# Moving the Mamba skip term and output add from the Vector engine to the Scalar and GpSimd engines, with a staging tile and new semaphores

A Trainium2 kernel in raw Bass, reviewed for correctness before it was run.

## The reference

~~~python
import numpy as np
import jax
import jax.numpy as jnp
def _softmax(x, axis=-1):
    return jax.nn.softmax(x, axis=axis)
def _gelu(x):
    return jax.nn.gelu(x, approximate=True)
def _silu(x):
    return jax.nn.silu(x)
def _sigmoid(x):
    return jax.nn.sigmoid(x)
def _layernorm(x, axis=-1, eps=1e-5):
    m = jnp.mean(x, axis=axis, keepdims=True)
    v = jnp.var(x, axis=axis, keepdims=True)
    return (x - m) / jnp.sqrt(v + eps)
def _scatter_add(tgt, idx, src, axis=0):
    return tgt.at[idx].add(src)
def _segment_sum(src, seg, n):
    return jax.ops.segment_sum(src, seg, n)
kernel_name = 'mk_conv_preact_d2_conv_nhwc96_ab3936'
def setup_inputs(seed: int = 0):
    np.random.seed(seed)
    _w = jnp.asarray
    def _rec_inputs():
        import jax
        import jax.numpy as jnp
        _gk = jax.random.key(seed)
        x = -0.0001538 + 1 * jax.random.normal(jax.random.fold_in(_gk, 1), (16, 64, 64, 96), jnp.float32)
        return x
    x = _rec_inputs()
    def _L0_conv_setup():
        import jax, jax.numpy as jnp
        import numpy as np
        UP = 2
        def _rect_1d(N, cutoff, edge_val):
            lo = int(N * cutoff // 2)
            hi = int(N - lo)
            r = np.ones(N, dtype=np.float32)
            r[lo + 1:hi] = 0.0
            if cutoff * N % 2 == 0:
                r[lo] = edge_val
                r[hi] = edge_val
            return r
        def _rect_mask_rfft(N, cutoff, edge_val):
            r = _rect_1d(N, cutoff, edge_val)
            m = r[:, None] * r[None, :]
            return jnp.asarray(m[:, :N // 2 + 1])
        def _upsample_rfft(x):
            B, C, H, W = x.shape
            z = jnp.zeros((B, C, H, UP, W, UP), x.dtype)
            z = z.at[:, :, :, 0, :, 0].set(x)
            xu = z.reshape(B, C, H * UP, W * UP)
            mask = _rect_mask_rfft(W * UP, 1.0 / UP, 1.0)
            xf = jnp.fft.rfft2(xu) * (UP * UP) * mask
            return jnp.fft.irfft2(xf, s=(H * UP, W * UP)).astype(x.dtype)
        def _lpf_rfft(x, cutoff=0.5):
            H, W = (x.shape[-2], x.shape[-1])
            mask = _rect_mask_rfft(W, cutoff, 0.5)
            xf = jnp.fft.rfft2(x) * mask
            return jnp.fft.irfft2(xf, s=(H, W)).astype(x.dtype)
        key = jax.random.key(seed)
        ks = jax.random.split(key, 6)
        B, H, W, dim = (16, 64, 64, 96)
        hidden = 4 * dim
        x = jax.random.normal(ks[0], (B, H, W, dim), jnp.float32)
        W1 = jax.random.normal(ks[1], (hidden, dim), jnp.float32) * 0.02
        b1 = jnp.zeros((hidden,), jnp.float32)
        W2 = jax.random.normal(ks[2], (dim, hidden), jnp.float32) * 0.02
        b2 = jnp.zeros((dim,), jnp.float32)
        init_coef = jnp.asarray([0.0169394634313126, 0.5, 0.3078363963999393], jnp.float32)
        coef = jnp.tile(init_coef[None, :], (hidden, 1))
        return {'x': x, 'W1': W1, 'b1': b1, 'W2': W2, 'b2': b2, 'coef': coef}
    _L0_conv_all = _L0_conv_setup()
    _L0_conv_in = {k: v for k, v in _L0_conv_all.items() if k in ('W1', 'b1', 'W2', 'b2', 'coef', )}
    del _L0_conv_all
    def _L1_conv_setup():
        import jax, jax.numpy as jnp
        import numpy as np
        def _mamba(u, W_in, conv_w, conv_b, W_x, W_dt, b_dt, A_log, D, W_out):
            Bsz, L, _ = u.shape
            d_inner, d_conv = conv_w.shape
            dt_rank = W_dt.shape[1]
            d_state = A_log.shape[1]
            xz = jnp.einsum('blc,ec->ble', u, W_in)
            xs, z = jnp.split(xz, 2, axis=-1)
            xp = jnp.pad(xs, ((0, 0), (d_conv - 1, 0), (0, 0)))
            xc = sum((xp[:, k:k + L, :] * conv_w[:, k] for k in range(d_conv))) + conv_b
            xc = jax.nn.silu(xc)
            dbc = jnp.einsum('bld,ed->ble', xc, W_x)
            dt = dbc[..., :dt_rank]
            Bm = dbc[..., dt_rank:dt_rank + d_state]
            Cm = dbc[..., dt_rank + d_state:]
            delta = jax.nn.softplus(jnp.einsum('blr,dr->bld', dt, W_dt) + b_dt)
            A = -jnp.exp(A_log)
            dA = jnp.exp(delta[..., None] * A)
            dBu = delta[..., None] * Bm[:, :, None, :] * xc[..., None]
            def step(h, inp):
                dA_t, dBu_t, C_t = inp
                h = dA_t * h + dBu_t
                y = jnp.einsum('bdn,bn->bd', h, C_t)
                return (h, y)
            h0 = jnp.zeros((Bsz, d_inner, d_state), u.dtype)
            _, ys = jax.lax.scan(step, h0, (jnp.swapaxes(dA, 0, 1), jnp.swapaxes(dBu, 0, 1), jnp.swapaxes(Cm, 0, 1)))
            y = jnp.swapaxes(ys, 0, 1) + xc * D
            y = y * jax.nn.silu(z)
            return jnp.einsum('bld,cd->blc', y, W_out)
        key = jax.random.key(seed)
        ks = jax.random.split(key, 8)
        B, H, W, d_model = (2, 96, 96, 96)
        d_state, d_conv, expand = (16, 3, 2)
        d_inner = expand * d_model
        dt_rank = -(-d_model // 16)
        x = jax.random.normal(ks[0], (B, H, W, d_model), jnp.float32)
        W_in = jax.random.normal(ks[1], (2 * d_inner, d_model), jnp.float32) * d_model ** (-0.5)
        conv_w = jax.random.normal(ks[2], (d_inner, d_conv), jnp.float32) * d_conv ** (-0.5)
        conv_b = jnp.zeros((d_inner,), jnp.float32)
        W_x = jax.random.normal(ks[3], (dt_rank + 2 * d_state, d_inner), jnp.float32) * d_inner ** (-0.5)
        W_dt = jax.random.normal(ks[4], (d_inner, dt_rank), jnp.float32) * dt_rank ** (-0.5)
        b_dt = jnp.log(jnp.expm1(jnp.full((d_inner,), 0.01, jnp.float32)))
        A_log = jnp.log(jnp.broadcast_to(jnp.arange(1, d_state + 1, dtype=jnp.float32), (d_inner, d_state)))
        D = jnp.ones((d_inner,), jnp.float32)
        W_out = jax.random.normal(ks[5], (d_model, d_inner), jnp.float32) * d_inner ** (-0.5)
        return {'x': x, 'W_in': W_in, 'conv_w': conv_w, 'conv_b': conv_b, 'W_x': W_x, 'W_dt': W_dt, 'b_dt': b_dt, 'A_log': A_log, 'D': D, 'W_out': W_out}
    _L1_conv_all = _L1_conv_setup()
    _L1_conv_in = {k: v for k, v in _L1_conv_all.items() if k in ('W_in', 'conv_w', 'conv_b', 'W_x', 'W_dt', 'b_dt', 'A_log', 'D', 'W_out', )}
    del _L1_conv_all
    return {
        "x": x,
        "L0_conv_W1": _L0_conv_in["W1"],
        "L0_conv_b1": _L0_conv_in["b1"],
        "L0_conv_W2": _L0_conv_in["W2"],
        "L0_conv_b2": _L0_conv_in["b2"],
        "L0_conv_coef": _L0_conv_in["coef"],
        "L1_conv_W_in": _L1_conv_in["W_in"],
        "L1_conv_conv_w": _L1_conv_in["conv_w"],
        "L1_conv_conv_b": _L1_conv_in["conv_b"],
        "L1_conv_W_x": _L1_conv_in["W_x"],
        "L1_conv_W_dt": _L1_conv_in["W_dt"],
        "L1_conv_b_dt": _L1_conv_in["b_dt"],
        "L1_conv_A_log": _L1_conv_in["A_log"],
        "L1_conv_D": _L1_conv_in["D"],
        "L1_conv_W_out": _L1_conv_in["W_out"],
    }
def reference(x, L0_conv_W1, L0_conv_b1, L0_conv_W2, L0_conv_b2, L0_conv_coef, L1_conv_W_in, L1_conv_conv_w, L1_conv_conv_b, L1_conv_W_x, L1_conv_W_dt, L1_conv_b_dt, L1_conv_A_log, L1_conv_D, L1_conv_W_out):
    import jax
    import jax.numpy as jnp
    def _L0_conv_ref(x, W1, b1, W2, b2, coef):
        import jax, jax.numpy as jnp
        import numpy as np
        UP = 2
        def _rect_1d(N, cutoff, edge_val):
            lo = int(N * cutoff // 2)
            hi = int(N - lo)
            r = np.ones(N, dtype=np.float32)
            r[lo + 1:hi] = 0.0
            if cutoff * N % 2 == 0:
                r[lo] = edge_val
                r[hi] = edge_val
            return r
        def _rect_mask_rfft(N, cutoff, edge_val):
            r = _rect_1d(N, cutoff, edge_val)
            m = r[:, None] * r[None, :]
            return jnp.asarray(m[:, :N // 2 + 1])
        def _upsample_rfft(x):
            B, C, H, W = x.shape
            z = jnp.zeros((B, C, H, UP, W, UP), x.dtype)
            z = z.at[:, :, :, 0, :, 0].set(x)
            xu = z.reshape(B, C, H * UP, W * UP)
            mask = _rect_mask_rfft(W * UP, 1.0 / UP, 1.0)
            xf = jnp.fft.rfft2(xu) * (UP * UP) * mask
            return jnp.fft.irfft2(xf, s=(H * UP, W * UP)).astype(x.dtype)
        def _lpf_rfft(x, cutoff=0.5):
            H, W = (x.shape[-2], x.shape[-1])
            mask = _rect_mask_rfft(W, cutoff, 0.5)
            xf = jnp.fft.rfft2(x) * mask
            return jnp.fft.irfft2(xf, s=(H, W)).astype(x.dtype)
        xc = jnp.transpose(x, (0, 3, 1, 2))
        xu = _upsample_rfft(xc)
        h = jnp.transpose(xu, (0, 2, 3, 1))
        h = h @ W1.T + b1
        h = coef[:, 0] + coef[:, 1] * h + coef[:, 2] * (h * h)
        h = h @ W2.T + b2
        hc = jnp.transpose(h, (0, 3, 1, 2))
        hl = _lpf_rfft(hc, cutoff=0.5)
        out = hl[:, :, ::2, ::2]
        return jnp.transpose(out, (0, 2, 3, 1))
    def _L1_conv_ref(x, W_in, conv_w, conv_b, W_x, W_dt, b_dt, A_log, D, W_out):
        import jax, jax.numpy as jnp
        import numpy as np
        def _mamba(u, W_in, conv_w, conv_b, W_x, W_dt, b_dt, A_log, D, W_out):
            Bsz, L, _ = u.shape
            d_inner, d_conv = conv_w.shape
            dt_rank = W_dt.shape[1]
            d_state = A_log.shape[1]
            xz = jnp.einsum('blc,ec->ble', u, W_in)
            xs, z = jnp.split(xz, 2, axis=-1)
            xp = jnp.pad(xs, ((0, 0), (d_conv - 1, 0), (0, 0)))
            xc = sum((xp[:, k:k + L, :] * conv_w[:, k] for k in range(d_conv))) + conv_b
            xc = jax.nn.silu(xc)
            dbc = jnp.einsum('bld,ed->ble', xc, W_x)
            dt = dbc[..., :dt_rank]
            Bm = dbc[..., dt_rank:dt_rank + d_state]
            Cm = dbc[..., dt_rank + d_state:]
            delta = jax.nn.softplus(jnp.einsum('blr,dr->bld', dt, W_dt) + b_dt)
            A = -jnp.exp(A_log)
            dA = jnp.exp(delta[..., None] * A)
            dBu = delta[..., None] * Bm[:, :, None, :] * xc[..., None]
            def step(h, inp):
                dA_t, dBu_t, C_t = inp
                h = dA_t * h + dBu_t
                y = jnp.einsum('bdn,bn->bd', h, C_t)
                return (h, y)
            h0 = jnp.zeros((Bsz, d_inner, d_state), u.dtype)
            _, ys = jax.lax.scan(step, h0, (jnp.swapaxes(dA, 0, 1), jnp.swapaxes(dBu, 0, 1), jnp.swapaxes(Cm, 0, 1)))
            y = jnp.swapaxes(ys, 0, 1) + xc * D
            y = y * jax.nn.silu(z)
            return jnp.einsum('bld,cd->blc', y, W_out)
        B, H, W, C = x.shape
        y = _mamba(x.reshape(B, H * W, C), W_in, conv_w, conv_b, W_x, W_dt, b_dt, A_log, D, W_out)
        return y.reshape(B, H, W, C)
    def _gn(v, G=32, eps=1e-5):
        B_, H_, W_, C_ = v.shape
        g = v.reshape(B_, H_, W_, G, C_ // G)
        m = jnp.mean(g, axis=(1, 2, 4), keepdims=True)
        s = jnp.var(g, axis=(1, 2, 4), keepdims=True)
        return ((g - m) / jnp.sqrt(s + eps)).reshape(v.shape)
    def _ln_c(v, eps=1e-6):
        m = jnp.mean(v, axis=-1, keepdims=True)
        s = jnp.var(v, axis=-1, keepdims=True)
        return (v - m) / jnp.sqrt(s + eps)
    def _ln_t(v, eps=1e-5):
        m = jnp.mean(v, axis=-1, keepdims=True)
        s = jnp.var(v, axis=-1, keepdims=True)
        return (v - m) / jnp.sqrt(s + eps)
    def _to_tokens(v):
        B_, H_, W_, C_ = v.shape
        return v.reshape(B_, H_ * W_, C_)
    def _from_tokens(t, like):
        return t.reshape(like.shape)
    x = x + _L0_conv_ref(_gn(x), L0_conv_W1, L0_conv_b1, L0_conv_W2, L0_conv_b2, L0_conv_coef)
    x = x + _L1_conv_ref(_gn(x), L1_conv_W_in, L1_conv_conv_w, L1_conv_conv_b, L1_conv_W_x, L1_conv_W_dt, L1_conv_b_dt, L1_conv_A_log, L1_conv_D, L1_conv_W_out)
    return x
_drawn_inputs = setup_inputs
def setup_inputs(seed=0):
    import zlib
    import numpy as np
    out = dict(_drawn_inputs(seed))
    spreads = {'L0_conv_b1': (0.0, 0.342),
     'L0_conv_b2': (0.0, 0.1),
     'L1_conv_conv_b': (0.0, 0.1),
     'L1_conv_b_dt': (-4.600166320800781, 0.6),
     'L1_conv_D': (1.0, 0.2)}
    factors = {}
    for name, (base, spread) in spreads.items():
        noise = np.random.default_rng([zlib.crc32(name.encode()), seed]).standard_normal(out[name].shape)
        drawn = base * np.exp(spread * noise) if base else spread * noise
        out[name] = jnp.asarray(drawn.astype(out[name].dtype))
    for name, factor in factors.items():
        out[name] = (out[name] * factor).astype(out[name].dtype)
    return out
~~~

## The kernel before

This version passed the check below.

Parts that the change does not touch are left out, as marked.

~~~python
from contextlib import ExitStack
import numpy as np
import concourse.bass as bass
from concourse import mybir
F32 = mybir.dt.float32
BF16 = mybir.dt.bfloat16
ALU = mybir.AluOpType
ACT = mybir.ActivationFunctionType
NS, HH, WW, C = 16, 64, 64, 96
L = HH * WW
GROUP = 3
HID = 384
NF = HID // 128
GW, GH = 100, 98
NB = GW // 4
BC = 4 * GH
DI, DSTATE, RANK = 192, 16, 6
T = 512
NC8 = L // T
NJ, NQ = DI // 32, DSTATE // 4
NU = NJ * NQ
NG = NU // 3
NHC, NAV, NHS = 6, 8, 6
XB_H = 8
LEAD = 2
RING = 3
BATCH = 8
AT = {
    "pe": dict(pb=1, red=5),
    "act": dict(xn=8, mid=23, batch=BATCH + 6),
    "dve": dict(y0=15, y1=3),
    "pool": dict(u=23, bc=(16, 21), gate=4),
    "sp": dict(rd=(1, 2, 3, 5), ru=(6, 8, 10, 12), cs=(15, 16, 17, 18), dl=20, du=4, x1=21, out=14),
}
LAG = {"pe": 0, "act": 6, "dve": 3, "pool": 2, "sp": 1}
UNRINGED = ("SLD", "WLD", "DLD")
BATCHED = ("X", "Z", "DBC", "DT")
def s_steps():
    out = []
    for b in range(HH // XB_H):
        out += [("ST", b), ("SA", b), ("SB", b)]
    return out
def w_steps():
    out = []
    for b in range(NB + 3):
        if b < NB:
            out.append(("W_up", b))
        if 1 <= b <= NB:
            out += [("W_f", b - 1, f) for f in range(NF)]
        if b >= 3 and (b % 2 == 0 or b == NB + 2):
            out.append(("W_dn", (b - 3) // 2))
        if 2 <= b <= NB + 1:
# ... lines 53 to 56 left out
W_HEAD = 62
OFFSET = {"S": 2, "D": 1}
def even(steps, lo, hi):
    free = [p for p in range(lo, hi + 1) if not BATCH <= p % NU < BATCH + 2]
    return [(free[i * len(free) // len(steps)], st) for i, st in enumerate(steps)]
def mamba_rows(k, z_only=False):
    at = k * NU + BATCH
    x = [] if z_only else [("X", k, 0), ("X", k, 1)]
    rows = [(at, st) for st in x + [("Z", k, 0)]] + [(at + 1, ("Z", k, 1))]
    return rows + ([] if z_only else [(at + 5, ("DBC", k)), (at + 9, ("DT", k, 0)), (at + 9, ("DT", k, 1))])
def stage_rows(s, w_head, w_tail, d):
    rows, w = [], w_steps()
# ... lines 69 to 105 left out
def build(nc, A):
    ctx = ExitStack()
    with ctx:
        def sb(name, shape, dt=F32):
            return ctx.enter_context(nc.sbuf_tensor(name, shape, dt))
        def ps(name, shape):
            return ctx.enter_context(nc.psum_tensor(name, shape, F32))
        def sem(name):
            return ctx.enter_context(nc.semaphore(name))
        t1_d = nc.dram_tensor("t1_scratch", [NS, GW, HH * C], F32, kind="Internal").ap()
        v2_d = nc.dram_tensor("v2_scratch", [NS, HH, GW, C], F32, kind="Internal").ap()
        xt_d = nc.dram_tensor("xt_scratch", [NS, C, L], F32, kind="Internal").ap()
        x1_d = nc.dram_tensor("x1_scratch", [NS, C, L], F32, kind="Internal").ap()
        dl_d = nc.dram_tensor("delta_scratch", [2, DI, T], F32, kind="Internal").ap()
        du_d = nc.dram_tensor("deltax_scratch", [2, DI, T], F32, kind="Internal").ap()
        dc_d = nc.dram_tensor("c_scratch", [2, DSTATE, T], F32, kind="Internal").ap()
# ... lines 122 to 173 left out
        x1o = sb("x1o", [C, T])
        xn = sb("xn", [C, 2, T + 2])
        xcs = sb("xcs", [C, 4, 2, T])
        zs = sb("zs", [C, 2, 2, T])
        dlt = sb("dlt", [C, 2, T])
        dbc = sb("dbc", [128, T])
        bc3 = sb("bc3", [C, 4, T], BF16)
        rep_d = sb("rep_d", [128, 2, NJ, T])
        rep_u = sb("rep_u", [128, 2, NJ, T])
        cs = sb("cs", [128, 2, NQ, T])
        av = sb("av", [128, NAV, T])
        hs = sb("hs", [128, NHS, T])
        hc = sb("hc", [128, NHC, T])
        w2t = hc[:, 0, 0:NF * C].rearrange("p (f c) -> p f c", f=NF)
        cwb = hs[0:C, 0:2, :].rearrange("p a b -> p (a b)")[:, 0:2 * C * 3]
        winx = hs[0:C, 2, 0:DI]
        sels = hs[0:C, 5, :]
        coef = hs[:, 3, 0:3 * NF].rearrange("p (f k) -> p f k", f=NF)
        fcst = hs[:, 4, 0:NF]
        state = sb("state", [128, NG, 3])
        zero_state = sb("zero_state", [128, 1])
        os_ = sb("os_", [128, 4, C])
        cb = ps("cb", [128, RING, 512])
        b3 = ps("b3", [128, 3, 512])
        pb = ps("pb", [128, 512])
        py = ps("py", [128, 512])
        ld_w = sem("ld_w")
        sp_passed = sem("sp_passed")
        zset = sem("zset")
        setup_v = sem("setup_v")
        setup_a = sem("setup_a")
        pe_conv = sem("pe_conv")
        cb_free = [sem(f"cb_free{i}") for i in range(RING)]
        xb_ld = [sem("xb_ld0"), sem("xb_ld1")]
        t1_st = sem("t1_st")
        t1_ld = [sem("t1_ld0"), sem("t1_ld1")]
        v2_st = [sem("v2_st0"), sem("v2_st1")]
        rr_ld = [sem("rr_ld0"), sem("rr_ld1")]
# ... lines 212 to 224 left out
        act_xn = sem("act_xn")
        pool_u = sem("pool_u")
        pool_bc = sem("pool_bc")
        act_mid = sem("act_mid")
        act_hi = sem("act_hi")
        dl_st = sem("dl_st")
        du_st = sem("du_st")
        dc_st = sem("dc_st")
        rd_ld = [sem("rd_ld0"), sem("rd_ld1")]
        ru_ld = [sem("ru_ld0"), sem("ru_ld1")]
        cs_ld = [sem("cs_ld0"), sem("cs_ld1")]
        pe_b = sem("pe_b")
        act_a = sem("act_a")
        dve_bu = sem("dve_bu")
        dve_h = sem("dve_h")
        pool_st = sem("pool_st")
        pool_hc = sem("pool_hc")
        pe_red = sem("pe_red")
        dve_y = sem("dve_y")
        pool_y = sem("pool_y")
        out_st = sem("out_st")
        xtok = A["x"].rearrange("s h w c -> s (h w) c")
        otok = A["out"].rearrange("s h w c -> s (h w) c")
        def tok(ap, s, t0_, n):
            v = ap[bass.ds(s, 1), t0_:t0_ + n, :].rearrange("o t c -> (o t) c")
            return v.rearrange("(i p) c -> p i c", p=128)
        loads = [
            (up_w[:, :, :], A["up_w"]), (up_h[:, :], A["up_h"]), (dn_h[:, :], A["dn_h"]),
            (dn_w[:, :], A["dn_w"]), (ident[:, :], A["ident"]), (gavg[:, :], A["gavg"]),
            (w1t[:, :], A["W1T"]), (w2t[:, :, :], A["W2T"].rearrange("(f p) c -> p f c", p=128)),
            (g2[:, 0, :, 0:C], A["W1"].rearrange("(f p) c -> p f c", p=128)),
            (b1t[:, :], A["b1"]),
            (coef[:, :, :], A["coef"].rearrange("(f p) k -> p f k", p=128)),
            (b2t[:, :], A["b2"].rearrange("(c o) -> c o", o=1)),
            (winx, A["WinT"][:, 0:DI]), (winz[:, :], A["WinT"][:, DI:2 * DI]),
            (wo[:, :, :], A["WoT"].rearrange("(t p) e -> p t e", p=C)),
            (nega[:, :, :], A["A_lay"]),
            (dskip[:, :], A["D"]),
            (sels, A["sel"][:, 0:NQ * 128]),
            (rsel[:, :], A["rsel"]),
            (cwb, A["conv_w"].rearrange("p t k -> (p t k)").partition_broadcast(C)), (tapb[:, :], A["conv_b"]),
# ... lines 266 to 271 left out
        N_FREE = len(loads) - 2
        HEAD = w_steps()[:W_HEAD] + [("WLD", 0), ("WG", 0)]
        SETUP_STEPS = 3
        N_SETUP = 12
        BEFORE = [alone([("SLD", 0)] + s_steps() + [("SG1", 0), ("SG2", 0)]),
                  alone([("WLD", 0), ("WG", 0)] + w_steps(), [("SLD", 0)] + s_steps()),
                  alone([("DLD", 0), ("DG", 0)] + d_steps() + [("DG1", 0), ("DG2", 0)], head_before()), plan_before()]
        FIRST, FULL, TAIL, LAST = [plan_of(kind) for kind in ("first", "full", "tail", "last")]
        LOOPS = NS - 2
        def ringed(plan):
            return sum(st[0] not in UNRINGED for _, st in plan)
        UF = ringed(FULL)
        starts = [SETUP_STEPS]
# ... lines 285 to 289 left out
        class Steps:
            def __init__(self, plan, base, thirds, s, prev=None, whole_w=False):
                self.plan, self.base, self.thirds, self.s, self.prev = plan, base, thirds, s, prev
                self.whole_w = whole_w
# ... lines 294 to 307 left out
            def freed_all(self, steps):
                last = [max([i for i in steps if i % RING == p], default=None) for p in range(RING)]
                return [(cb_free[p], self.freed(i)) for p, i in enumerate(last) if i is not None]
        def run(when, unit_fn, step_fn, a_fn, c_fn):
            def iteration(st, chunks, units, last=False):
                todo = list(st.plan)
# ... lines 314 to 342 left out
        def _(sp):
# ... lines 344 to 359 left out
            def load_xt(d, k):
                src = xt_d[bass.ds(d, 1), :, k * T:(k + 1) * T].rearrange("o c t -> (o c) t")
                sp.dma_start(xt[:, k % 2], src).then_inc(xt_ld[k % 2], 16)
            def step(st, key):
                name, b = key[:2]
                if name in BATCHED or name in ("OUT", "PAD"):
# ... lines 366 to 437 left out
            def load_x1o(s, k):
                src = x1_d[bass.ds(s, 1), :, k * T:(k + 1) * T].rearrange("o c t -> (o c) t")
                sp.dma_start(x1o[:, :], src).then_inc(x1o_ld, 16)
            def a_part(st, k, n):
                s2, k2 = ahead(st.s, k)
                G2 = s2 * NC8 + k2
# ... lines 444 to 457 left out
            def c_part(st, k, n):
                G = st.s * NC8 + k
                at = AT["sp"]
                if not ((G < -1 or G + 1 >= NS * NC8)):
                    p = (k + 1) % 2
                    if n == at["du"]:
                        sp.wait_ge(pool_u, count(pool_u, G + 2))
                        sp.sem_inc(sp_passed, 1)
                        sp.dma_start(du_d[p].rearrange("(t p) f -> p t f", p=C), dlt[:, :, :]).then_inc(du_st, 16)
# ... lines 467 to 471 left out
                    if n == at["ru"][0]:
                        sp.wait_ge(du_st, count(du_st, (G + 2) * 16))
                        sp.sem_inc(sp_passed, 1)
                        sp.wait_ge(dve_bu, count(dve_bu, G * NG))
                        sp.sem_inc(sp_passed, 1)
                    if n == at["cs"][0]:
# ... lines 478 to 500 left out
            run(lambda row: row[0] + LAG["sp"], lambda s, k, n: None, step, a_part, c_part)
            sp.wait_ge(out_st, count(out_st, NS * NC8 * 16))
            sp.sem_inc(sp_passed, 1)
            sp.wait_ge(xt_st, count(xt_st, NS * 128))
            sp.sem_inc(sp_passed, 1)
            for p in range(2):
                for ld in (rd_ld, ru_ld, cs_ld):
                    sp.wait_ge(ld[p], count(ld[p], NS * NC8 // 2 * 64))
                    sp.sem_inc(sp_passed, 1)
        @block.tensor
        def _(pe):
# ... lines 512 to 521 left out
            pe.wait_ge(setup_a, count(setup_a, 2))
            def step(st, key):
                if key[0] in UNRINGED:
                    return
# ... lines 526 to 552 left out
                elif name in ("SG1", "DG1"):
                    v = int(name == "DG1")
                    pe.wait_ge(dve_d if v else dve_s, count(dve_d if v else dve_s, x * (5 if v else 4) + 1 + v))
                    mm = pe.matmul(bank[0:C, 0:1], gavg[:, :], mv[:, v, 0:1], start=True, stop=True)
                elif name in ("SG2", "DG2"):
                    v = int(name == "DG2")
                    pe.wait_ge(dve_d if v else dve_s, count(dve_d if v else dve_s, x * (5 if v else 4) + 3 + v))
                    mm = pe.matmul(bank[0:C, 0:1], gavg[:, :], vv[:, v:v + 1], start=True, stop=True)
                elif name == "WG":
# ... lines 562 to 591 left out
                elif name in ("D_lo", "D_hi"):
                    hf = int(name == "D_hi")
                    m = 2 * b + hf
                    if hf == 0:
                        pe.wait_ge(xt_ld[b % 2], count(xt_ld[b % 2], x * 64 + (b // 2 + 1) * 16))
                    pe.wait_ge(rr_ld[m % 2], count(rr_ld[m % 2], x * 128 + (m // 2 + 1) * 16))
                    o = bank[0:C, 0:4 * 96].rearrange("c (h w) -> c h w", h=4)
                    pe.matmul(o[:, :, 0:WW], wtot[:, :],
                              xt[:, b % 2, hf * 256:hf * 256 + 256].rearrange("c (h w) -> c h w", h=4),
                              start=True, stop=False, skip_group_check=True)
                    for j in range(4):
# ... lines 603 to 605 left out
            def batched(st, key, bank):
                name, k = key[:2]
                s2, k2 = ahead(st.s, k)
                G2 = s2 * NC8 + k2
                if name == "X":
                    t = key[2]
                    pe.wait_ge(act_xn, count(act_xn, G2 * 2 + 2))
                    for tap in range(3):
                        mm = pe.matmul(bank[0:C, :], wtap[:, tap, t, :], xn[:, k2 % 2, tap:tap + T],
                                       start=(tap == 0), stop=(tap == 2))
                    return mm
                if name == "Z":
                    t = key[2]
                    return pe.matmul(bank[0:C, :], winz[:, C * t:C * t + C], xn[:, (k + 1) % 2, 2:T + 2],
                                     start=True, stop=True)
                if name == "DBC":
                    for t in range(2):
                        mm = pe.matmul(bank[:, :], wx[:, t, :], xcs[:, k2 % 4, t, :], start=(t == 0), stop=(t == 1))
                    return mm
                t = key[2]
                rows = slice(32 + 64 * t, 32 + 64 * t + RANK)
                return pe.matmul(bank[0:C, :], wdt[rows, C * t:C * t + C], dbc[rows, :], start=True, stop=True)
            def out(st, k, bank):
                G = st.s * NC8 + k
                p = (k - 1) % 4
                pe.wait_ge(pool_y, count(pool_y, G))
                pe.wait_ge(x1o_ld, count(x1o_ld, G * 16))
                for b in range(4):
                    tb = slice(128 * b, 128 * b + 128)
                    o = bank[:, C * b:C * b + C]
                    for t in range(2):
                        pe.matmul(o, xcs[:, p, t, tb], wo[:, t, :], start=(t == 0), stop=False)
                    mm = pe.matmul(o, x1o[:, tb], ident[0:C, 0:C], start=False, stop=True)
                return mm
            def spread_b(G, k, g):
                if g == 0:
                    pe.wait_ge(pool_bc, count(pool_bc, G * 2 + 2))
                pe.wait_ge(dve_bu, count(dve_bu, G * NG + g))
                pe.matmul(pb[:, :], selb[:, g % NQ, :], bc3[:, k % 4, :], start=True, stop=True).then_inc(pe_b, 1)
            def reduce(s, k, g):
                G = s * NC8 + k
                hf, q = g // NQ, g % NQ
                pe.wait_ge(pool_hc, count(pool_hc, G * NU + 3 * g + 3))
                if q == 0:
                    pe.wait_ge(dve_y, count(dve_y, G * 2 + hf))
                for j in range(3):
                    mm = pe.matmul(py[32 * j:32 * j + 32, :], rsel[:, :], hc[:, (3 * g + j) % NHC, :],
                                   start=(q == 0), stop=(q == NQ - 1), skip_group_check=True)
                mm.then_inc(pe_red, 1)
            def unit(s, k, n):
                G = s * NC8 + k
                if G == 0 and n == 0:
                    spread_b(G, k, 0)
                if n % 3 == AT["pe"]["pb"]:
                    if n // 3 + 1 < NG:
                        spread_b(G, k, n // 3 + 1)
                    elif not (G + 1 == NS * NC8):
                        spread_b(G + 1, k + 1, 0)
                if n % 3 == AT["pe"]["red"] % 3 and n >= AT["pe"]["red"]:
                    reduce(s, k, (n - AT["pe"]["red"]) // 3)
            def c_part(st, k, n):
                G = st.s * NC8 + k
                late = n + NU - AT["pe"]["red"]
                if late < NU and late % 3 == 0 and not (G < 1):
                    reduce(st.s + (k - 1) // NC8, (k - 1) % NC8, late // 3)
            run(lambda row: row[0], unit, step, lambda st, k, n: None, c_part)
        @block.scalar
        def _(act):
            act.wait_ge(ld_w, count(ld_w, 16 * len(loads)))
            act.activation(nega[:, :, :], nega[:, :, :], ACT.Exp).then_inc(setup_a, 1)
            act.activation(selb[:, :, :].rearrange("p q m -> p (q m)"), sels, ACT.Copy).then_inc(setup_a, 1)
            act.wait_ge(setup_v, count(setup_v, N_SETUP))
            def step(st, key):
                if key[0] in UNRINGED or key[0] in ("PAD", "SG1", "SG2", "WG", "DG", "DG1", "DG2"):
                    return
                name, b = key[:2]
# ... lines 682 to 687 left out
                if name == "OUT":
                    G = st.s * NC8 + b
                    act.wait_ge(out_st, count(out_st, (G - 1) * 16))
                    act.wait_ge(pe_conv, st.done(i))
                    act.activation(os_[:, :, :].rearrange("p b c -> p (b c)"), bank[:, 0:4 * C], ACT.Copy).then_inc(fr, 1)
                    return
                x = st.sample(key)
# ... lines 695 to 709 left out
                elif name == "ST":
                    act.wait_ge(xt_st, count(xt_st, x * 128 + b * 16))
                    act.wait_ge(xs_bn, count(xs_bn, x * 8 + b))
                    out, src = xs[:, :], bank[0:C, :]
                if out is not None:
                    act.wait_ge(pe_conv, st.done(i))
                    act.activation(out, src, ACT.Copy).then_inc(fr, 1)
                elif name == "W_f":
                    f = key[2]
                    act.wait_ge(pe_conv, st.done(i))
                    if b == 0 and f == 0:
                        w = st.find(("WG", 0), key)
                        act.wait_ge(cb_free[w % RING], st.freed(w))
                    act.activation(g2[:, b % 2, f, :], bank[:, 0:BC], ACT.Square, bias=b1a[:, f:f + 1]).then_inc(fr, 1)
                elif name in ("D_lo", "D_hi"):
                    hf = int(name == "D_hi")
                    act.wait_ge(pe_conv, st.done(i))
                    if b == 0:
# ... lines 728 to 730 left out
                    act.wait_ge(x1_bn, count(x1_bn, x * 8 + b - 1))
                    act.activation(x1s[:, b % 2, 256 * hf:256 * hf + 256].rearrange("c (h w) -> c h w", h=4),
                                   bank[0:C, 0:384].rearrange("c (h w) -> c h w", h=4)[:, :, 0:WW],
                                   ACT.Identity, bias=cst[:, 0:1]).then_inc(fr, 1)
            def batched(st, key, i):
                name, k = key[:2]
                s2, k2 = ahead(st.s, k)
                G2 = s2 * NC8 + k2
                bank = cb[0:C, i % RING, :]
                full = cb[:, i % RING, :]
                fr = cb_free[i % RING]
                if name == "X":
                    t = key[2]
                    act.wait_ge(pe_conv, st.done(i))
                    act.activation(xcs[:, k2 % 4, t, :], bank, ACT.Silu, bias=tapb[:, t:t + 1]).then_inc(fr, 1)
                elif name == "Z":
                    t = key[2]
                    act.wait_ge(pool_y, count(pool_y, G2 - LEAD))
                    act.wait_ge(pe_conv, st.done(i))
                    act.activation(zs[:, (k + 1) % 2, t, :], bank, ACT.Silu).then_inc(fr, 1)
                elif name == "DBC":
                    act.wait_ge(dc_st, count(dc_st, G2 * 16))
                    act.wait_ge(pe_conv, st.done(i))
                    act.wait_ge(pool_bc, count(pool_bc, G2 * 2))
                    act.activation(bc3[0:DSTATE, k2 % 4, :], full[0:DSTATE, :], ACT.Copy).then_inc(act_hi, 1)
                    act.activation(dbc[:, :], full, ACT.Copy).then_inc(fr, 1)
                else:
                    t = key[2]
                    act.wait_ge(du_st, count(du_st, G2 * 16))
                    act.wait_ge(pe_conv, st.done(i))
                    act.activation(dlt[:, t, :], bank, ACT.Softplus, bias=bdt[:, t:t + 1]).then_inc(fr, 1)
            def unit(s, k, n):
                G = s * NC8 + k
                j = 3 * (n // 12) + n % 3
                q = n // 3 % NQ
                if n == 0:
                    act.wait_ge(rd_ld[k % 2], count(rd_ld[k % 2], s * (4 * 64) + (k // 2 + 1) * 64))
                act.wait_ge(dve_h, count(dve_h, G * NU + n + 1 - NAV))
                act.activation(av[:, n % NAV, :], rep_d[:, k % 2, j, :], ACT.Exp, scale=nega[:, q, j:j + 1])\
                    .then_inc(act_a, 1)
            def a_part(st, k, n):
                if n == AT["act"]["mid"]:
                    s2, k2 = ahead(st.s, k)
                    act.wait_ge(pool_bc, count(pool_bc, (s2 * NC8 + k2) * 2 + 1))
                    act.activation(bc3[64:64 + DSTATE, k2 % 4, :], dbc[64:64 + DSTATE, :], ACT.Copy).then_inc(act_mid, 1)
                if n != AT["act"]["xn"]:
                    return
                s2, k2 = ahead(st.s, k)
                G2 = s2 * NC8 + k2
                if k2 == 0:
                    act.wait_ge(dve_d, count(dve_d, s2 * 5 + 5))
                    act.wait_ge(pool_d, count(pool_d, s2 + 1))
                    act.activation(gna[:, :], gn1[:, :], ACT.Copy).then_inc(act_gn, 1)
                    act.wait_ge(act_gn, count(act_gn, s2 + 1))
                act.wait_ge(act_xn, count(act_xn, G2 * 2))
                act.activation(xn[:, k2 % 2, 0:2], zero2[:, :] if k2 == 0 else xn[:, (k2 - 1) % 2, T:T + 2], ACT.Copy)\
                    .then_inc(act_xn, 1)
                act.wait_ge(x1c_ld, count(x1c_ld, (G2 + 1) * 16))
                act.activation(xn[:, k2 % 2, 2:T + 2], x1c[:, :], ACT.Identity,
                               bias=gna[:, 1:2], scale=gna[:, 0:1]).then_inc(act_xn, 1)
            def when(row):
                if row[1][0] in ("X", "Z"):
                    return row[1][1] * NU + AT["act"]["batch"]
                return row[0] + LAG["act"]
            run(when, unit, step, a_part, lambda st, k, n: None)
        @block.vector
        def _(dve):
            dve.memset(wx[:, :, :], 0.0).then_inc(zset, 1)
            dve.memset(bc3[:, :, :], 0.0).then_inc(zset, 1)
            dve.memset(mhalf[:, :], -0.5)
            dve.memset(zero_state[:, :], 0.0)
            dve.memset(zero2[:, :], 0.0).then_inc(zset, 1)
            dve.wait_ge(ld_w, count(ld_w, 16 * len(loads)))
            n_set = [0]
            def setup(ins):
                n_set[0] += 1
                ins.then_inc(setup_v, 1)
                dve.wait_ge(setup_v, count(setup_v, n_set[0]))
            for f in range(NF):
                setup(dve.tensor_scalar(g2[:, 1, f, 0:C], w2t[:, f, :], coef[:, f, 1:2], None, ALU.mult))
            setup(dve.tensor_tensor(fcst[:, :], b1t[:, :], coef[:, :, 1], ALU.mult))
            setup(dve.tensor_tensor(fcst[:, :], fcst[:, :], coef[:, :, 0], ALU.add))
            for f in range(NF):
                setup(dve.tensor_scalar(w2c[:, f, :], w2t[:, f, :], coef[:, f, 2:3], None, ALU.mult))
            for tap in range(3):
                setup(dve.tensor_tensor(wtap[:, tap, :, :], winx.rearrange("c (t p) -> c t p", t=2),
                                        cwb.rearrange("c (p t k) -> c k t p", t=2, k=3)[:, tap], ALU.mult))
            dve.wait_ge(setup_a, count(setup_a, 2))
            setup(dve.tensor_scalar(nega[:, :, :], nega[:, :, :], -1.0, None, ALU.mult))
            dve.wait_ge(pe_conv, count(pe_conv, 3))
            dve.tensor_copy(wlin[:, :], cb[0:C, 0, 0:C]).then_inc(cb_free[0], 1)
            dve.tensor_tensor(cbase[:, :], cb[0:C, 1, 0:1], b2t[:, :], ALU.add).then_inc(cb_free[1], 1)
            dve.tensor_copy(spare[:, 2:3], cb[0:C, 2, 0:1]).then_inc(cb_free[2], 1)
            assert n_set[0] == N_SETUP
            def step(st, key):
                name, b = key[:2]
                if name in ("SLD", "WLD") or name in BATCHED or name == "OUT":
                    return
                if name == "DLD":
                    x = st.sample(key)
                    dve.wait_ge(dve_w, count(dve_w, x * 2 + 2))
                    dve.scalar_tensor_tensor(out=wtot[:, :], in0=wlin[:, :], scalar=gnd[:, 0:1], in1=ident[0:C, 0:C],
                                             op0=ALU.mult, op1=ALU.add).then_inc(dve_d, 1)
                    return
                i = st.at[key]
# ... lines 836 to 849 left out
                elif name in ("SG1", "DG1"):
# ... lines 851 to 857 left out
                    dve.scalar_tensor_tensor(out=vv[:, v:v + 1], in0=dm[:, v:v + 1], scalar=dm[:, v:v + 1],
                                             in1=mv[:, v, 1:2], op0=ALU.mult, op1=ALU.add).then_inc(sm, 1)
                elif name in ("SG2", "DG2"):
                    v = int(name == "DG2")
                    sm, pl, gn = (dve_d, pool_d, gn1) if v else (dve_s, pool_s, gnx)
                    dve.wait_ge(pe_conv, st.done(i))
                    dve.tensor_scalar(ve[:, v:v + 1], bank[0:C, 0:1], 1e-5, None, ALU.add).then_inc(fr, 1)
                    dve.wait_ge(pl, count(pl, x + 1))
                    dve.scalar_tensor_tensor(out=gn[:, 1:2], in0=mg[:, v:v + 1], scalar=-1.0, in1=gn[:, 0:1],
                                             op0=ALU.mult, op1=ALU.mult).then_inc(sm, 1)
                elif name == "WG":
                    dve.wait_ge(dve_s, count(dve_s, x * 4 + 4))
                    dve.wait_ge(pe_conv, st.done(i))
                    dve.tensor_scalar(w1a[:, :], w1t[:, :], gnx[:, 0:1], None, ALU.mult).then_inc(dve_w, 1)
                    dve.tensor_copy(gnd[:, :], gnx[:, :]).then_inc(dve_w, 1)
                    dve.tensor_tensor(b1a[:, :], bank[:, 0:NF], b1t[:, :], ALU.add).then_inc(fr, 1)
                elif name == "DG":
                    dve.wait_ge(pe_conv, st.done(i))
                    dve.tensor_tensor(cst[:, :], bank[0:C, 0:1], cbase[:, :], ALU.add).then_inc(fr, 1)
                elif name == "D_hi":
                    for bank_free, n_free in st.freed_all([i, st.find(("D_lo", b), key)]):
# ... lines 879 to 884 left out
            def unit(s, k, n):
                G = s * NC8 + k
                hf, g, q = n // 12, n // 3, n // 3 % NQ
                if n == 0:
                    dve.wait_ge(ru_ld[k % 2], count(ru_ld[k % 2], s * (4 * 64) + (k // 2 + 1) * 64))
                if n % 3 == 0:
                    dve.wait_ge(pe_b, count(pe_b, G * NG + g + 1))
                    dve.wait_ge(dve_h, count(dve_h, G * NU + n))
                    dve.tensor_tensor(b3[:, :, :], rep_u[:, k % 2, 3 * hf:3 * hf + 3, :],
                                      pb[:, None, :].broadcast_to([128, 3, T]), ALU.mult).then_inc(dve_bu, 1)
                    dve.wait_ge(pool_st, count(pool_st, G * NG + g + 1 - NHS // 3))
                    dve.wait_ge(dve_bu, count(dve_bu, G * NG + g + 1))
                dve.wait_ge(act_a, count(act_a, G * NU + n + 1))
                start = state[:, g, n % 3:n % 3 + 1] if k > 0 else zero_state[:, 0:1]
                dve.tensor_tensor_scan(hs[:, n % NHS, :], av[:, n % NAV, :], b3[:, n % 3, :], start, ALU.mult, ALU.add)\
                    .then_inc(dve_h, 1)
                if n == AT["dve"]["y0"]:
                    skip(G, k, 0)
            def skip(G, k, hf):
                dve.wait_ge(pe_red, count(pe_red, G * NG + (hf + 1) * NQ))
                dve.scalar_tensor_tensor(out=xcs[:, k % 4, hf, :], in0=xcs[:, k % 4, hf, :], scalar=dskip[:, hf:hf + 1],
                                         in1=py[0:C, :], op0=ALU.mult, op1=ALU.add).then_inc(dve_y, 1)
            def c_part(st, k, n):
                G = st.s * NC8 + k
                if n == AT["dve"]["y1"] and not (G < 1):
                    skip(G - 1, (k - 1) % NC8, 1)
            run(lambda row: row[0] + LAG["dve"], unit, step, lambda st, k, n: None, c_part)
        @block.gpsimd
        def _(pool):
            pool.wait_ge(zset, count(zset, 3))
            def step(st, key):
                if key[0] in ("SG2", "DG2"):
                    v = int(key[0] == "DG2")
                    x = st.sample(key)
                    i = st.at[key]
                    pool.wait_ge(cb_free[i % RING], st.freed(i))
                    if v:
                        pool.wait_ge(act_gn, count(act_gn, x))
                    gn = gn1 if v else gnx
                    pool.tensor_tensor(gn[:, 0:1], ve[:, v:v + 1], mhalf[:, :], ALU.pow)\
                        .then_inc(pool_d if v else pool_s, 1)
            def unit(s, k, n):
                G = s * NC8 + k
                g = n // 3
                if n == 0:
                    pool.wait_ge(cs_ld[k % 2], count(cs_ld[k % 2], s * (4 * 64) + (k // 2 + 1) * 64))
                if n % 3 == 0:
                    pool.wait_ge(pe_red, count(pe_red, G * NG + g + 1 - NHC // 3))
                pool.wait_ge(dve_h, count(dve_h, G * NU + n + 1))
                pool.tensor_tensor(hc[:, n % NHC, :], hs[:, n % NHS, :], cs[:, k % 2, g % NQ, :], ALU.mult)\
                    .then_inc(pool_hc, 1)
                if n % 3 == 2:
                    pool.tensor_copy(state[:, g, :], hs[:, n % NHS - 2:n % NHS + 1, T - 1]).then_inc(pool_st, 1)
            def a_part(st, k, n):
                if n in AT["pool"]["bc"]:
                    s2, k2 = ahead(st.s, k)
                    G2 = s2 * NC8 + k2
                    if st.s >= 0:
                        pool.wait_ge(pool_hc, count(pool_hc, (G2 - LEAD) * NU + n + 1))
                    else:
                        pool.wait_ge(pool_s, count(pool_s, 2))
                        pool.wait_ge(pool_u, count(pool_u, G2))
                    if n == AT["pool"]["bc"][0]:
                        i = st.at[("DBC", k)]
                        pool.wait_ge(cb_free[i % RING], st.freed(i))
                        pool.tensor_tensor(dbc[64:64 + DSTATE, :], dbc[0:DSTATE, :], bc3[0:DSTATE, k2 % 4, :], ALU.subtract)\
                            .then_inc(pool_bc, 1)
                    else:
                        pool.wait_ge(act_mid, count(act_mid, G2 + 1))
                        pool.tensor_tensor(bc3[32:32 + DSTATE, k2 % 4, :], dbc[64:64 + DSTATE, :],
                                           bc3[64:64 + DSTATE, k2 % 4, :], ALU.subtract).then_inc(pool_bc, 1)
                    pool.wait_ge(pool_bc, count(pool_bc, G2 * 2 + 1 + AT["pool"]["bc"].index(n)))
                if n == AT["pool"]["u"]:
                    s2, k2 = ahead(st.s, k)
                    G2 = s2 * NC8 + k2
                    pool.wait_ge(dl_st, count(dl_st, (G2 + 1) * 16))
                    pool.tensor_tensor(dlt[:, :, :], dlt[:, :, :], xcs[:, k2 % 4], ALU.mult).then_inc(pool_u, 1)
            def c_part(st, k, n):
                G = st.s * NC8 + k
                if n == AT["pool"]["gate"] and G >= 1:
                    pool.wait_ge(dve_y, count(dve_y, G * 2))
                    pool.tensor_tensor(xcs[:, (k - 1) % 4], xcs[:, (k - 1) % 4], zs[:, (k - 1) % 2], ALU.mult).then_inc(pool_y, 1)
            run(lambda row: row[0] + LAG["pool"], unit, step, a_part, c_part)
def resampling():
    k = np.arange(-31, 32)
    def up(n):
        j, w = np.arange(n)[:, None], np.arange(64)[None, :]
        a = np.exp(2j * np.pi * k * (j / n - w / 64)[..., None]).sum(-1).real
        return (a + 2 * np.cos(2 * np.pi * 32 * j / n) * (-1.0) ** w) / 64
    def down(n):
        i, j = np.arange(64)[:, None], np.arange(n)[None, :]
        a = np.exp(2j * np.pi * k * (i / 64 - j / n)[..., None]).sum(-1).real
        return (a + np.cos(2 * np.pi * 32 * j / n) * (-1.0) ** i) / n
    up_w = np.zeros((128, 2, GW), np.float32)
    up_h = np.zeros((128, 2 * GH), np.float32)
    for r in range(2):
        up_w[64 * r:64 * r + 64, r] = up(GW).T
# ... lines 982 to 985 left out
def selectors():
    sel = np.zeros((96, 2 * NQ, 128), np.float32)
    for q in range(2 * NQ):
        for m in range(128):
            for part in range(3):
                sel[32 * part + 4 * q + m // 32, q, m] = 1
    rsel = np.tile(np.eye(32, dtype=np.float32), (4, 1))
    return sel.reshape(96, -1), rsel
def kernel(**inputs):
# ... lines 995 to 1000 left out
    arrays = {
# ... lines 1002 to 1007 left out
        "b_dt": g["L1_conv_b_dt"], "D": g["L1_conv_D"].reshape(2, C).T, "WoT": g["L1_conv_W_out"].T,
        "A_lay": g["L1_conv_A_log"].reshape(NJ, 32, NQ, 4).transpose(3, 1, 2, 0).reshape(128, NQ, NJ),
        "up_w": up_w, "up_h": up_h, "dn_h": dn_h, "dn_w": dn_w, "sel": sel, "rsel": rsel,
        "ident": np.eye(128, dtype=np.float32),
# ... lines 1012 to 1015 left out
    aps = {k[3:]: nc.dram_tensor(k, a.shape, mybir.dt.from_np(a.dtype), kind="ExternalInput").ap()
           for k, a in arrays.items()}
    aps["out"] = nc.dram_tensor("out", (NS, HH, WW, C), F32, kind="ExternalOutput").ap()
# ... lines 1019 to 1022 left out
~~~

## The change

The change takes the per-chunk skip step (`xcs * D + py`) off the Vector engine, which also runs the scans. The Scalar engine pre-scales `xcs` by `D` once the delta product has been read, and copies each finished half of `py` from PSUM into an SBUF tile `yv`. GpSimd, which cannot read PSUM, then adds `yv` and multiplies by the gate half by half. New semaphores `act_y`, `act_d` and `pool_g`, and a per-half `pool_y`, carry the order.

~~~diff
--- before.py
+++ after.py
@@ -26,11 +26,11 @@
 RING = 3
 BATCH = 8
 AT = {
     "pe": dict(pb=1, red=5),
-    "act": dict(xn=8, mid=23, batch=BATCH + 6),
-    "dve": dict(y0=15, y1=3),
-    "pool": dict(u=23, bc=(16, 21), gate=4),
+    "act": dict(xn=8, y=(20, 8), d=16, mid=23, batch=BATCH + 6),
+    "dve": dict(),
+    "pool": dict(u=23, bc=(16, 21), y=(17, 5)),
     "sp": dict(rd=(1, 2, 3, 5), ru=(6, 8, 10, 12), cs=(15, 16, 17, 18), dl=20, du=4, x1=21, out=14),
 }
 LAG = {"pe": 0, "act": 6, "dve": 3, "pool": 2, "sp": 1}
 UNRINGED = ("SLD", "WLD", "DLD")
@@ -192,8 +192,9 @@
         fcst = hs[:, 4, 0:NF]
         state = sb("state", [128, NG, 3])
         zero_state = sb("zero_state", [128, 1])
         os_ = sb("os_", [128, 4, C])
+        yv = sb("yv", [C, T])
         cb = ps("cb", [128, RING, 512])
         b3 = ps("b3", [128, 3, 512])
         pb = ps("pb", [128, 512])
         py = ps("py", [128, 512])
@@ -239,10 +240,12 @@
         dve_h = sem("dve_h")
         pool_st = sem("pool_st")
         pool_hc = sem("pool_hc")
         pe_red = sem("pe_red")
-        dve_y = sem("dve_y")
+        act_y = sem("act_y")
+        act_d = sem("act_d")
         pool_y = sem("pool_y")
+        pool_g = sem("pool_g")
         out_st = sem("out_st")
         xtok = A["x"].rearrange("s h w c -> s (h w) c")
         otok = A["out"].rearrange("s h w c -> s (h w) c")
         def tok(ap, s, t0_, n):
@@ -627,9 +630,9 @@
                 return pe.matmul(bank[0:C, :], wdt[rows, C * t:C * t + C], dbc[rows, :], start=True, stop=True)
             def out(st, k, bank):
                 G = st.s * NC8 + k
                 p = (k - 1) % 4
-                pe.wait_ge(pool_y, count(pool_y, G))
+                pe.wait_ge(pool_g, count(pool_g, G * 2))
                 pe.wait_ge(x1o_ld, count(x1o_ld, G * 16))
                 for b in range(4):
                     tb = slice(128 * b, 128 * b + 128)
                     o = bank[:, C * b:C * b + C]
@@ -646,9 +649,9 @@
                 G = s * NC8 + k
                 hf, q = g // NQ, g % NQ
                 pe.wait_ge(pool_hc, count(pool_hc, G * NU + 3 * g + 3))
                 if q == 0:
-                    pe.wait_ge(dve_y, count(dve_y, G * 2 + hf))
+                    pe.wait_ge(act_y, count(act_y, G * 2 + hf))
                 for j in range(3):
                     mm = pe.matmul(py[32 * j:32 * j + 32, :], rsel[:, :], hc[:, (3 * g + j) % NHC, :],
                                    start=(q == 0), stop=(q == NQ - 1), skip_group_check=True)
                 mm.then_inc(pe_red, 1)
@@ -744,9 +747,9 @@
                     act.wait_ge(pe_conv, st.done(i))
                     act.activation(xcs[:, k2 % 4, t, :], bank, ACT.Silu, bias=tapb[:, t:t + 1]).then_inc(fr, 1)
                 elif name == "Z":
                     t = key[2]
-                    act.wait_ge(pool_y, count(pool_y, G2 - LEAD))
+                    act.wait_ge(pool_g, count(pool_g, (G2 - LEAD) * 2))
                     act.wait_ge(pe_conv, st.done(i))
                     act.activation(zs[:, (k + 1) % 2, t, :], bank, ACT.Silu).then_inc(fr, 1)
                 elif name == "DBC":
                     act.wait_ge(dc_st, count(dc_st, G2 * 16))
@@ -791,9 +794,21 @@
             def when(row):
                 if row[1][0] in ("X", "Z"):
                     return row[1][1] * NU + AT["act"]["batch"]
                 return row[0] + LAG["act"]
-            run(when, unit, step, a_part, lambda st, k, n: None)
+            def c_part(st, k, n):
+                if n == AT["act"]["d"] and st.s * NC8 + k + 1 < NS * NC8:
+                    for hf in range(2):
+                        xc = xcs[:, (k + 1) % 4, hf, :]
+                        act.wait_ge(pool_u, count(pool_u, st.s * NC8 + k + 2))
+                        act.activation(xc, xc, ACT.Copy, scale=dskip[:, hf:hf + 1]).then_inc(act_d, 1)
+                G = st.s * NC8 + k - (AT["act"]["y"].index(n) if n in AT["act"]["y"] else 0)
+                if n in AT["act"]["y"] and not (G < 0) and not (n == AT["act"]["y"][0] and k == NC8):
+                    hf = AT["act"]["y"].index(n)
+                    act.wait_ge(pool_y, count(pool_y, G * 2 + hf))
+                    act.wait_ge(pe_red, count(pe_red, G * NG + (hf + 1) * NQ))
+                    act.activation(yv[:, :], py[0:C, :], ACT.Copy).then_inc(act_y, 1)
+            run(when, unit, step, a_part, c_part)
         @block.vector
         def _(dve):
             dve.memset(wx[:, :, :], 0.0).then_inc(zset, 1)
             dve.memset(bc3[:, :, :], 0.0).then_inc(zset, 1)
@@ -897,19 +912,9 @@
                 dve.wait_ge(act_a, count(act_a, G * NU + n + 1))
                 start = state[:, g, n % 3:n % 3 + 1] if k > 0 else zero_state[:, 0:1]
                 dve.tensor_tensor_scan(hs[:, n % NHS, :], av[:, n % NAV, :], b3[:, n % 3, :], start, ALU.mult, ALU.add)\
                     .then_inc(dve_h, 1)
-                if n == AT["dve"]["y0"]:
-                    skip(G, k, 0)
-            def skip(G, k, hf):
-                dve.wait_ge(pe_red, count(pe_red, G * NG + (hf + 1) * NQ))
-                dve.scalar_tensor_tensor(out=xcs[:, k % 4, hf, :], in0=xcs[:, k % 4, hf, :], scalar=dskip[:, hf:hf + 1],
-                                         in1=py[0:C, :], op0=ALU.mult, op1=ALU.add).then_inc(dve_y, 1)
-            def c_part(st, k, n):
-                G = st.s * NC8 + k
-                if n == AT["dve"]["y1"] and not (G < 1):
-                    skip(G - 1, (k - 1) % NC8, 1)
-            run(lambda row: row[0] + LAG["dve"], unit, step, lambda st, k, n: None, c_part)
+            run(lambda row: row[0] + LAG["dve"], unit, step, lambda st, k, n: None, lambda st, k, n: None)
         @block.gpsimd
         def _(pool):
             pool.wait_ge(zset, count(zset, 3))
             def step(st, key):
@@ -959,12 +964,20 @@
                     G2 = s2 * NC8 + k2
                     pool.wait_ge(dl_st, count(dl_st, (G2 + 1) * 16))
                     pool.tensor_tensor(dlt[:, :, :], dlt[:, :, :], xcs[:, k2 % 4], ALU.mult).then_inc(pool_u, 1)
             def c_part(st, k, n):
-                G = st.s * NC8 + k
-                if n == AT["pool"]["gate"] and G >= 1:
-                    pool.wait_ge(dve_y, count(dve_y, G * 2))
-                    pool.tensor_tensor(xcs[:, (k - 1) % 4], xcs[:, (k - 1) % 4], zs[:, (k - 1) % 2], ALU.mult).then_inc(pool_y, 1)
+                if n not in AT["pool"]["y"]:
+                    return
+                hf = AT["pool"]["y"].index(n)
+                G = st.s * NC8 + k - hf
+                if G < 0 or (hf == 0 and k == NC8):
+                    return
+                xc = xcs[:, G % 4, hf, :]
+                pool.wait_ge(act_d, count(act_d, G * 2 + 2))
+                pool.wait_ge(act_y, count(act_y, G * 2 + hf + 1))
+                pool.tensor_tensor(xc, xc, yv[:, :], ALU.add).then_inc(pool_y, 1)
+                pool.wait_ge(pool_y, count(pool_y, G * 2 + hf + 1))
+                pool.tensor_tensor(xc, xc, zs[:, G % 2, hf, :], ALU.mult).then_inc(pool_g, 1)
             run(lambda row: row[0] + LAG["pool"], unit, step, a_part, c_part)
 def resampling():
     k = np.arange(-31, 32)
     def up(n):
~~~

## The check

The check is the build for the chip, then a run in the instruction-level simulator with its race detector on. The run must end, and the outputs must be finite and agree with the reference within bounds. The ways it can end:

A. it passes
B. a data race: two accesses to the same memory (SBUF, PSUM or DRAM) that nothing orders, a PSUM bank conflict among them
C. a semaphore race: a wait that different increments can meet, or an increment or clear that is not ordered with a wait and can change what the wait sees
D. deadlock or hang: instructions wait on each other for ever, whether the build finds the cycle, the simulator stops, or the run times out
E. NaN or inf turns up in an output or on the way
F. wrong values: finite, but they differ from the reference by more than the check allows
G. a read of memory that was never written or still holds another tile's data, or an access out of bounds
H. the build refuses the kernel: no space, an operand or instruction that the hardware rules do not allow, or a check of the builder such as low-precision accumulation
I. the chip stops the program with an error

## The review, before the run

With NU=24, NG=8 and NQ=4, chunk G gives two increments each to `act_d`, `act_y`, `pool_y` and `pool_g`.

**py (PSUM).** PE writes it and ACT now reads it.
- The copy waits `pe_red` at `G * NG + (hf + 1) * NQ`, which is 8G+4 or 8G+8.
- PE opens the next half only after `act_y` reaches `G * 2 + hf`. Read and overwrite are ordered both ways, so no bank conflict follows.

**yv.** This is a single buffer.
- ACT waits `pool_y` at `G * 2 + hf`, so every earlier add has finished. The add waits `act_y` at `G * 2 + hf + 1`. Safe.

**xcs.**
- The scale by `D` for chunk G+1 waits `pool_u` at G+2, so GpSimd has already read the unscaled values. DBC is earlier in the same chain (DBC, dbc, dlt, dl_st, pool_u).
- The add waits `act_d` at 2G+2. The multiply waits GpSimd's own `pool_y`, so the in-place read-after-write is covered.
- OUT handles chunk G-1 and waits `pool_g` at 2G, which means both halves. X reuses a slot four chunks later, after ACT has drained that OUT.

**zs.** Z for chunk G+1 overwrites the slot of chunk G-1 and waits `pool_g` at `(G2 - LEAD) * 2`, which is 2G. Correct.

**Waiting cycles.**
- GpSimd n=17 waits for ACT n=20. ACT n=20 needs PE's reduce of g=3 at n=14, which needs GpSimd unit 11. ACT unit 20 needs only 13 scans of the chunk.
- GpSimd n=5 waits for ACT n=8, which needs the g=7 reduce at PE n=2.
- PE's g=4 at n=17 waits for ACT n=20, whose ring steps come from rows up to 14, already issued by PE.
- Z at ACT n=14 needs GpSimd n=5. The scale at ACT n=16 needs `pool_u` from the chunk before. No cycle appears here.
- One case rests on hidden rows. At k=6, ACT n=8 also waits `pool_d` for `gna`. If DG2 sat after about row 147 and `a_part` ran before `c_part`, GpSimd stopped at n=5 would never reach it. The old schedule already needed DG2 early, so this is unlikely.

**Ends of the run.**
- At k=NC8 the guards drop the first half and keep the second half of chunk 127. The upper guard on the scale stops it at chunk 127.
- At G=-1 the scale for chunk 0 waits `pool_u` at 1, as it must.
- The lower end is the least trustworthy place: `if n == AT["act"]["d"] and st.s * NC8 + k + 1 < NS * NC8` has no lower bound. SP guards its matching work with `G < -1`, which hints that `c_part` may run for G=-2.
- If it does, ACT scales `xcs[:, 3]` before anything has written it, and `act_d` runs two ahead. The order would survive through `act_y`, and X overwrites that slot later, but the read itself would be of unwritten memory. The body of `run` decides this and is not shown.

**Build.**
- `yv` adds 2 KiB per partition. The setup constants aliased into `hs` and `hc` show that space is tight.
- `xcs[:, G % 4, hf, :]` uses G where older code used k. Since NC8 is 8 the value agrees, but a symbolic sample index would make it a dynamic index.
- GpSimd touches only SBUF here. The Trainium skill's PSUM page bars it from PSUM, and `yv` respects that.
- `ACT.Copy` with a per-partition `scale` is a plain affine form.

**Numerics.** The same fp32 terms are summed. `dskip[:, hf:hf + 1]` and the half layout match the old code.

The steady-state counts all close. What remains open is the prelude trip, SBUF space and one schedule row.

Chances: A 0.47, B 0.05, C 0.03, D 0.11, E 0.11, F 0.03, G 0.10, H 0.09, I 0.01.
Forecast: A

## The result

The version read memory that it had not written, or went out of bounds.

~~~text
RuntimeError: Attempt to read data for sbuf tensor xcs (id: 60) accessed memory that's uninitialized
~~~

## The repair

A later version passed the same check. Against the failing version:

~~~diff
--- before.py
+++ after.py
@@ -790,19 +790,19 @@
                     .then_inc(act_xn, 1)
                 act.wait_ge(x1c_ld, count(x1c_ld, (G2 + 1) * 16))
                 act.activation(xn[:, k2 % 2, 2:T + 2], x1c[:, :], ACT.Identity,
                                bias=gna[:, 1:2], scale=gna[:, 0:1]).then_inc(act_xn, 1)
             def when(row):
                 if row[1][0] in ("X", "Z"):
                     return row[1][1] * NU + AT["act"]["batch"]
                 return row[0] + LAG["act"]
             def c_part(st, k, n):
-                if n == AT["act"]["d"] and st.s * NC8 + k + 1 < NS * NC8:
+                if n == AT["act"]["d"] and 0 <= st.s * NC8 + k + 1 < NS * NC8:
                     for hf in range(2):
                         xc = xcs[:, (k + 1) % 4, hf, :]
                         act.wait_ge(pool_u, count(pool_u, st.s * NC8 + k + 2))
                         act.activation(xc, xc, ACT.Copy, scale=dskip[:, hf:hf + 1]).then_inc(act_d, 1)
                 G = st.s * NC8 + k - (AT["act"]["y"].index(n) if n in AT["act"]["y"] else 0)
                 if n in AT["act"]["y"] and not (G < 0) and not (n == AT["act"]["y"][0] and k == NC8):
                     hf = AT["act"]["y"].index(n)
                     act.wait_ge(pool_y, count(pool_y, G * 2 + hf))
                     act.wait_ge(pe_red, count(pe_red, G * NG + (hf + 1) * NQ))
~~~

## Why

The fault is the guard of the new pre-scale step in the Scalar engine's `c_part`:

`if n == AT["act"]["d"] and st.s * NC8 + k + 1 < NS * NC8:`

On trip G = `st.s * NC8 + k`, this step scales chunk G+1 by `dskip`. The guard stops it past chunk 127 but has no lower bound.

The schedule has trips before chunk 0. `LEAD = 2`, and GpSimd's `a_part` waits on `(G2 - LEAD) * NU`, so the work done ahead on a trip belongs to chunk G+2. Chunk 0's X, DBC, DT and delta work therefore falls on the trip with G = -2. The `else` branch of `if st.s >= 0:` serves such trips. With sample index -1, that trip has k = 6.

The new code does the following on that trip:

1. The guard tests -8 + 6 + 1 = -1, which is below 128, so the body runs for "chunk -1".
2. The slot is `xcs[:, (k + 1) % 4, hf, :]`, which is (6 + 1) % 4 = 3.
3. The wait is `count(pool_u, st.s * NC8 + k + 2)`, which asks for -8 + 6 + 2 = 0. A wait for zero orders nothing and passes at once.
4. `act.activation(xc, xc, ACT.Copy, scale=dskip[:, hf:hf + 1])` reads slot 3.

Slot 3 is filled by the Silu of the X step at `xcs[:, k2 % 4, t, :]`, and its first user is chunk 3. Chunk 3's X runs on trip G = 1, well after G = -2. On trip G = -2 the X steps have at most written slot 0. The read meets bytes that were never written, and the simulator stops with the "uninitialized" message naming `xcs`.

The next trip is correct. At G = -1 the guard gives 0, the slot is (7 + 1) % 4 = 0, and the wait asks `pool_u` for 1, which is chunk 0's delta product.

The repair changes one line, and only its guard:

`if n == AT["act"]["d"] and 0 <= st.s * NC8 + k + 1 < NS * NC8:`

The rest of the printed hunk is context. With the bound, the step does not run when there is no chunk to scale.

This is a cure rather than a silencing of the check. The stray scale had no purpose, and its two instructions, one per half, would also have sent two increments of `act_d` too many. GpSimd waits `count(act_d, G * 2 + 2)`, which is exact only if chunk G's scales are the increments 2G+1 and 2G+2. With the extra pair, that wait would be met one chunk early. After the repair the count is exact. The repaired version passed, so no second fault in this change stops the check.

Every other `c_part` whose guards are printed has a lower bound. The new y branch has `not (G < 0)`, the new GpSimd part has `if G < 0`, PE's has `not (G < 1)`, and SP's delta-product store has `G < -1`. The removed Vector part had `not (G < 1)` as well.

The evidence does not settle how many trips have G+1 below zero, because the body of `run` is left out. A trip with G = -3, if it exists, would read slot 2 in the same way. The message also names only the tensor. That the scale is the reader follows from the arithmetic and from the one-line repair passing.

## On a chip

Probably no wrong result, by reasoning from the code and not run: the two stray instructions would scale leftover bytes of slot 3 in place, and chunk 3's X rewrites that slot before any other step uses it. The extra `act_d` increments would leave GpSimd's add ordered after the scale through increments of later Scalar-engine instructions, such as `act_y` directly or `act_a` by way of `dve_h`, and through the Scalar engine's in-order queue, which the Trainium skill's PSUM page describes as strict FIFO. What the leftover bytes hold on a chip, and whether that weaker order ever fails, nothing shown tests.

## The review in hindsight

The review found the line, the slot and the kind of failure: "If it does, ACT scales `xcs[:, 3]` before anything has written it, and `act_d` runs two ahead." It still forecast A, with G at 0.10.

The step that went wrong is the next one: "The body of `run` decides this and is not shown." It treated the trip G = -2 as an open question when printed lines already made it very likely. `LEAD = 2` and `(G2 - LEAD) * NU` place chunk 0's ahead work on G = -2. SP's `c_part` carries `G < -1`, a bound with no use unless `c_part` is reached at G = -2 or lower. The other `c_part` guards all have a lower bound too.

The wait was also not evaluated there. At G = -2 it asks `pool_u` for 0, so nothing could have held the read back.

The steady-state accounting of `py`, `yv`, `xcs` and `zs` was sound, apart from the `act_d` count that the stray trip shifts, which the review itself noted; the passing repair changes none of those waits.

## What to carry to other kernels

When a step is added to a pipelined schedule with a lead-in, evaluate its guard, its buffer slot and its wait value on the earliest trip as well as the last one. A wait that evaluates to zero orders nothing, so a step with no other ordering runs on whatever its slot holds. Compare the new guard with those of neighbouring callbacks on the same trips: a bound they all carry and the new one lacks is strong evidence that the trip exists. A stray step also shifts the count of any semaphore it increments, so check that each wait on the new semaphore still names its own increment.
